# A change to a kernel

A Trainium2 kernel in raw Bass. Each change is traced through the code before it is run; then its result is given, and at the end why.

## The inputs

From the reference program:

~~~python
kernel_name = 'mk_dlrm_tower_d1_rec_r8_c3a659'
~~~

The reference program's inputs, by name, type and shape:

~~~text
dense_ctx: float32 [2048, 16]
ids: int32 [2048, 39]
tbl_0: float32 [1000, 16]
tbl_1: float32 [1250, 16]
tbl_2: float32 [12500, 16]
tbl_3: float32 [12500, 16]
tbl_4: float32 [125000, 16]
tbl_5: float32 [125000, 16]
tbl_6: float32 [1000, 16]
tbl_7: float32 [1000, 16]
tbl_8: float32 [1000, 16]
tbl_9: float32 [125000, 16]
tbl_10: float32 [125000, 16]
tbl_11: float32 [1250, 16]
tbl_12: float32 [1000, 16]
tbl_13: float32 [12500, 16]
tbl_14: float32 [1250, 16]
tbl_15: float32 [1250, 16]
tbl_16: float32 [12500, 16]
tbl_17: float32 [1000, 16]
tbl_18: float32 [1250, 16]
tbl_19: float32 [125000, 16]
tbl_20: float32 [1250, 16]
tbl_21: float32 [1000, 16]
tbl_22: float32 [125000, 16]
tbl_23: float32 [1000, 16]
tbl_24: float32 [125000, 16]
tbl_25: float32 [1000, 16]
tbl_26: float32 [1250, 16]
tbl_27: float32 [1000, 16]
tbl_28: float32 [1250, 16]
tbl_29: float32 [1250, 16]
tbl_30: float32 [1000, 16]
tbl_31: float32 [12500, 16]
tbl_32: float32 [125000, 16]
tbl_33: float32 [1250, 16]
tbl_34: float32 [125000, 16]
tbl_35: float32 [1250, 16]
tbl_36: float32 [1250, 16]
tbl_37: float32 [1000, 16]
tbl_38: float32 [1250, 16]
W_top1: float32 [272, 512]
b_top1: float32 [512]
W_top2: float32 [512, 256]
b_top2: float32 [256]
W_top3: float32 [256, 1]
L0_rec_W0: float32 [1521, 128]
L0_rec_W1: float32 [4992, 128]
~~~

## The kernel

This version passes the check below. Lines that stand in the diff are not repeated here, as marked.

~~~python
import numpy as np
import concourse.bass as bass
from concourse import mybir
from contextlib import ExitStack
F32, F32R, BF16, I32 = mybir.dt.float32, mybir.dt.float32r, mybir.dt.bfloat16, mybir.dt.int32
ACT, ALU = mybir.ActivationFunctionType, mybir.AluOpType
BATCH, FIELDS, DIM = 2048, 39, 16
OUT = 128
DENSE, HID1, HID2 = 16, 512, 256
P = 128
TILE = 128
SUPER = 256
CHUNK = 32
COLS = CHUNK * DIM
N_SUPER = BATCH // SUPER
CHUNKS = SUPER // CHUNK
TILE_CHUNKS = TILE // CHUNK
PARTS = 3
ROWS = PARTS * FIELDS
ROTATIONS = ((0, 1, 6, 31, 0), (0, 2, 12, 23, 13), (0, 3, 7, 22, 0))
SLOTS = 5
SLOT_DMAS = [16 * sum(r[u] > 0 for r in ROTATIONS) for u in range(SLOTS)]
SLOT_PAIRS = ((0, 1), (0, 2), (1, 2), (0, 3), (1, 3), (2, 3), (0, 4))
GROUPS = len(SLOT_PAIRS)
LAST, LAST_ROWS = GROUPS - 1, 2 * FIELDS
WEIGHTS = GROUPS + 1
SUBS = COLS // P
# ... lines 28 to 34 stand in the diff
MOMENTS_AT = 3
TURN_X1_AT = 1
# ... lines 37 to 68 stand in the diff
            return ctx.enter_context(nc.sbuf_tensor(name, shape, dt))
        def sem(name):
            return ctx.enter_context(nc.semaphore(name))
        w0_high = sb("w0_high", [ROWS, WEIGHTS, OUT], F32R)
        w0_low = sb("w0_low", [ROWS, WEIGHTS, OUT], F32R)
        w1_sb = sb("w1_sb", [OUT, FIELDS, OUT])
        top1a_sb = sb("top1a_sb", [P, 2, HID1])
        top2_sb = sb("top2_sb", [P, HID1 // P, HID2])
# ... lines 77 to 97 stand in the diff
        x1_turned = sb("x1_turned", [OUT, COLS])
        x1_sb = sb("x1_sb", [P, 2, SUBS * OUT])
        diag = sb("diag", [P, 2, SUBS, SUB_SAMPLES, MOMENTS])
        moments = sb("moments", [OUT, 2, MOMENTS, TILE])
        res_sb = sb("res_sb", [P, 2, SUPER])
        hid1_sb = sb("hid1_sb", [P, HID1 // P, SUPER])
        hid2_sb = sb("hid2_sb", [P, HID2 // P, SUPER])
        y_sb = sb("y_sb", [1, SUPER])
        waited = sb("waited", [1, 2])
        scratch = moments[:ROWS, 0].rearrange("p m b -> p (m b)")
# ... lines 108 to 113 stand in the diff
        cin2_ps = ctx.enter_context(nc.psum_tensor("cin2_ps", [OUT, TILE], F32))
# ... lines 115 to 136 stand in the diff
        cin1_done, x1_turn, x1_done = sem("cin1_done"), sem("x1_turn"), sem("x1_done")
        diag_sel, diag_done = sem("diag_sel"), sem("diag_done")
        mom_sum, mom_done = sem("mom_sum"), sem("mom_done")
        cin2_sum, res_done = sem("cin2_sum"), sem("res_done")
        hid1_sum, hid1_done = sem("hid1_sum"), sem("hid1_done")
        hid2_sum, hid2_done = sem("hid2_sum"), sem("hid2_done")
        y_sum, y_done, y_stored = sem("y_sum"), sem("y_done"), sem("y_stored")
        def at_least(eng, semaphore, value):
            if not isinstance(value, int) or value > 0:
                eng.wait_ge(semaphore, value)
        def over_superblocks(eng, one):
            one(0)
            with eng.Fori(1, N_SUPER - 1) as sb_i:
                one(sb_i)
# ... lines 151 to 156 stand in the diff
            if isinstance(s, int) and s == 0:
                return None
            return TOP_AT_LAST.get((k, g)) if is_last(s) else TOP_AT.get((k, g))
# ... lines 160 to 168 stand in the diff
                    for j in range(PARTS):
# ... lines 170 to 185 stand in the diff
            sp.dma_start(w1_sb[:, :, :], w1).then_inc(w1_loaded, 16)
            for dst, src in ((top1a_sb, w_top1a), (top2_sb, w_top2), (top3_sb, w_top3),
                             (bias1_sb, b_top1), (bias2_sb, b_top2)):
# ... lines 189 to 210 stand in the diff
            store_y(N_SUPER - 1)
            sp.wait_ge(y_stored, 16 * N_SUPER)
        @block.gpsimd
        def _(pool):
            nc.gpsimd.memset(diag[:, 0], 0.0).then_inc(ones_ready, 1)
            nc.gpsimd.memset(diag[:, 1], 0.0).then_inc(ones_ready, 1)
            def superblock(s, b):
                for t in range(2):
                    for f in range(FIELDS):
                        pool.indirect_dma_start(
                            out=emb[:, b, t, f * DIM:(f + 1) * DIM], out_offset=None, in_=tables[f],
                            in_offset=bass.IndirectOffsetOnAxis(ap=idx_sb[:, b, t, f:f + 1], axis=0),
                        ).then_inc(gathered[t], 16)
            def before_next(s):
# ... lines 225 to 231 stand in the diff
            pool.wait_ge(waited_ready, 1)
            pool.wait_ge(idx_ready, 1)
            superblock(0, 0)
            before_next(0)
            with pool.Fori(0, N_SUPER // 2 - 1) as pair:
                superblock(2 * pair + 1, 1)
                before_next(2 * pair + 1)
                superblock(2 * pair + 2, 0)
                before_next(2 * pair + 2)
# ... lines 241 to 267 stand in the diff
                at_least(act, pairs_used, n + 1 - GROUPS)
                nc.scalar.copy(pairs_high[:, g, :], pairs[:, bp, :]).then_inc(pairs_rounded, 1)
            def store_cin1(c, k):
                act.wait_ge(pairs_used, GROUPS * (c + 1))
                at_least(act, x1_turn, c)
                nc.scalar.copy(x1_turned[:, :], cin1_ps[k % 2][:, :]).then_inc(cin1_done, 1)
            def store_x1(c, k):
                act.wait_ge(x1_turn, c + 1)
                at_least(act, mom_sum, SUBS * (c - 1))
                nc.scalar.copy(x1_sb[:, k % 2, :], x1_ps[:, :]).then_inc(x1_done, 1)
            def store_moments(c, k, j):
                act.wait_ge(mom_sum, SUBS * c + j + 1)
                first = (k % TILE_CHUNKS * SUBS + j) * SUB_SAMPLES
                nc.scalar.copy(moments[:, k // TILE_CHUNKS, :, first:first + SUB_SAMPLES],
                               mom_ps[j % 2][:, :MOM].rearrange("p (b m) -> p m b", m=MOMENTS)).then_inc(mom_done, 1)
            def store_sums(s, t):
                act.wait_ge(mom_done, SUBS * TILE_CHUNKS * (2 * s + t + 1))
                nc.scalar.copy(res_sb[:, 0, t * TILE:(t + 1) * TILE], moments[:, t, FIELDS, :]).then_inc(res_done, 1)
            def store_cin2(s, t):
                act.wait_ge(cin2_sum, 2 * s + t + 1)
                nc.scalar.copy(res_sb[:, 1, t * TILE:(t + 1) * TILE], cin2_ps[:, :]).then_inc(res_done, 1)
            def hidden1(s, half, sums):
                act.wait_ge(hid1_sum, 2 * s + half + 1)
                for j in range(2):
                    o = 2 * half + j
                    nc.scalar.activation(hid1_sb[:, o, :], sums[j], ACT.Relu,
                                         bias=bias1_sb[:, o:o + 1]).then_inc(hid1_done, 1)
            def hidden2(s, sums):
                act.wait_ge(hid2_sum, s + 1)
                for j in range(HID2 // P):
                    nc.scalar.activation(hid2_sb[:, j, :], sums[j], ACT.Relu,
                                         bias=bias2_sb[:, j:j + 1]).then_inc(hid2_done, 1)
            def store_result(s):
                act.wait_ge(y_sum, s + 1)
                at_least(act, y_stored, 16 * s)
                nc.scalar.copy(y_sb[:, :], top_ps[0:1, 0, :]).then_inc(y_done, 1)
            TOP_STEPS = [lambda s: hidden1(s, 0, top_halves), lambda s: hidden1(s, 1, top_halves),
                         lambda s: hidden2(s, top_halves), store_result]
            def superblock(s):
                first = isinstance(s, int) and s == 0
# ... lines 308 to 314 stand in the diff
                    if before:
# ... lines 316 to 338 stand in the diff
                        store_sums(s - 1, 1)
                        store_cin2(s - 1, 1)
                    if k == 2 * TILE_CHUNKS - 1:
                        store_sums(s, 0)
                        store_cin2(s, 0)
            act.wait_ge(dense_loaded, 32)
            nc.scalar.copy(dense_parts[:, 0, :], dense_raw).then_inc(dense_split, 1)
            act.wait_ge(dense_split, 2)
            nc.scalar.copy(dense_parts[:, 1, :], dense_rest).then_inc(dense_split, 1)
            act.wait_ge(w0_ready, 1)
# ... lines 349 to 362 stand in the diff
            over_superblocks(act, superblock)
            c = N_SUPER * CHUNKS - 1
            store_cin1(c, CHUNKS - 1)
            store_x1(c, CHUNKS - 1)
            for j in range(SUBS):
                store_moments(c, CHUNKS - 1, j)
            store_sums(N_SUPER - 1, 1)
            store_cin2(N_SUPER - 1, 1)
            hidden1(N_SUPER - 1, 0, end_hidden1[:2])
            hidden1(N_SUPER - 1, 1, end_hidden1[2:])
            hidden2(N_SUPER - 1, end_hidden2)
# ... lines 374 to 395 stand in the diff
                dve.wait_ge(pairs_rounded, n + 1)
                at_least(dve, pairs_used, n + 1 - GROUPS)
                nc.vector.tensor_tensor(pairs_low[:r, g, :], pairs[:r, bp, :], pairs_high[:r, g, :].bitcast(F32),
                                        ALU.subtract).then_inc(pairs_split, 1)
            def fill_diagonal(c, k):
                dve.wait_ge(diag_sel, c + 1)
                at_least(dve, mom_sum, SUBS * (c - 1))
                fields = misc_ps[:, :SUBS * FIELDS].rearrange("p (j m) -> p j m", m=FIELDS)
                shape = [P, SUBS, SUB_SAMPLES, FIELDS]
                nc.vector.tensor_tensor(
                    diag[:, k % 2, :, :, 0:FIELDS], fields.unsqueeze(2).to_broadcast(shape),
                    mask_sb[:, :].unsqueeze(1).unsqueeze(3).to_broadcast(shape), ALU.mult,
                ).then_inc(diag_done, 1)
            def take_indices(s, b):
                nc.vector.tensor_copy(idx_sb[:, b], ids_sb[:, bass.ds(2 * s, 2), :]).then_inc(idx_ready, 1)
            dve.wait_ge(ids_loaded, 16)
# ... lines 412 to 418 stand in the diff
            dve.wait_ge(dense_split, 1)
            nc.vector.tensor_tensor(dense_rest, dense_raw, dense_parts[:, 0, :], ALU.subtract).then_inc(dense_split, 1)
            dve.wait_ge(dense_split, 3)
            nc.vector.tensor_tensor(dense_parts[:, 2, :], dense_rest, dense_parts[:, 1, :], ALU.subtract).then_inc(dense_split, 1)
            dve.wait_ge(pair_loaded, 16)
            nc.vector.tensor_tensor(w0_sb[:, :, :], pair_raw[:, :, 0, :], pair_raw[:, :, 1, :], ALU.add).then_inc(w0_ready, 1)
# ... lines 425 to 437 stand in the diff
                        if g >= LOW_LAG:
# ... lines 439 to 450 stand in the diff
                        take_indices(s + 2, s % 2)
            over_superblocks(dve, superblock)
            for g in range(GROUPS - LOW_LAG, GROUPS):
                low_pairs(N_SUPER * CHUNKS - 1, CHUNKS - 1, g)
# ... lines 455 to 476 stand in the diff
                if g == 0:
                    at_least(pe, cin1_done, c - 1)
                if g == LAST:
                    mm(cin1_ps[k % 2][:, :], w0_low[:, LAST, :], pairs_high[:, g, :], start=False, stop=False)
                    pe.wait_ge(high_copied, 16 * (c + 1))
                    last = mm(cin1_ps[k % 2][:, :], w0_low[:, LAST + 1, :], pairs_low[:, g, :], start=False, stop=True)
                else:
                    mm(cin1_ps[k % 2][:, :], w0_high[:, g, :], pairs_high[:, g, :], start=(g == 0), stop=False)
                    mm(cin1_ps[k % 2][:, :], w0_low[:, g, :], pairs_high[:, g, :], start=False, stop=False)
                    last = mm(cin1_ps[k % 2][:, :], w0_high[:, g, :], pairs_low[:, g, :], start=False, stop=False)
                last.then_inc(pairs_used, 1)
            def turn_x1(c):
                pe.wait_ge(cin1_done, c + 1)
# ... lines 490 to 496 stand in the diff
                    pe.wait_ge(x1_done, c + 1)
                    pe.wait_ge(diag_done, c + 1)
                at_least(pe, mom_done, SUBS * c + j - 1)
                mm(mom_ps[j % 2][:, :MOM], x1_sb[:, k % 2, j * OUT:(j + 1) * OUT], diag[:, k % 2, j, :, :],
                   start=True, stop=True).then_inc(mom_sum, 1)
            def cin2(s, t, fields):
                for m in fields:
                    if m == 0:
                        pe.wait_ge(mom_done, SUBS * TILE_CHUNKS * (2 * s + t + 1))
                        at_least(pe, res_done, 2 * (2 * s + t))
                    last = mm(cin2_ps[:, :], w1_sb[:, m, :], moments[:, t, m, :], start=(m == 0), stop=(m == FIELDS - 1))
                    if m == FIELDS - 1:
                        last.then_inc(cin2_sum, 1)
            def hidden1(s, half):
                if half:
                    pe.wait_ge(hid1_done, 4 * s + 2)
                else:
                    pe.wait_ge(res_done, 4 * (s + 1))
                    at_least(pe, y_done, s)
                for j in range(2):
                    o = (2 * half + j) * P
                    for i in range(2):
                        mm(top_ps[:, j, :], top1a_sb[:, i, o:o + P], res_sb[:, i, :], start=(i == 0), stop=False)
                    last = mm(top_ps[:, j, :], dense_sb[:, BATCH + o:BATCH + o + P],
                              dense_sb[:, bass.ds(s * SUPER, SUPER)], start=False, stop=True)
                last.then_inc(hid1_sum, 1)
            def hidden2(s):
                pe.wait_ge(hid1_done, 4 * (s + 1))
                for j in range(HID2 // P):
                    for i in range(HID1 // P):
                        last = mm(top_ps[:, j, :], top2_sb[:, i, j * P:(j + 1) * P], hid1_sb[:, i, :],
                                  start=(i == 0), stop=(i == HID1 // P - 1))
                last.then_inc(hid2_sum, 1)
            def result(s):
                pe.wait_ge(hid2_done, 2 * (s + 1))
                for i in range(HID2 // P):
                    last = mm(top_ps[0:1, 0, :], top3_sb[:, i:i + 1], hid2_sb[:, i, :],
# ... lines 534 to 547 stand in the diff
            pe.wait_ge(top_loaded, 5 * 16)
            pe.wait_ge(dense_ready, 2 * 16 * len(DENSE_PAIRS))
            def shared_use(s, k, use):
                first, last = isinstance(s, int) and s == 0, is_last(s)
                uses = [u for _, u in shared_uses(k, first, last)]
                c = CHUNKS * s + k
# ... lines 554 to 578 stand in the diff
                    c = CHUNKS * s + k
                    before = not (first and k == 0)
                    uses = dict(shared_uses(k, first, is_last(s)))
                    for g in range(GROUPS):
# ... lines 583 to 588 stand in the diff
                            sum_moments(c - 1, (k - 1) % CHUNKS, g - MOMENTS_AT)
                        slot = (k % TILE_CHUNKS - 1) * GROUPS + g - CIN2_AT
                        if slot >= 0 and not (first and k < TILE_CHUNKS):
                            fields = range(slot * CIN2_STEP, min(FIELDS, (slot + 1) * CIN2_STEP))
                            if k < TILE_CHUNKS:
                                cin2(s - 1, 1, fields)
                            else:
                                cin2(s, 0, fields)
                        if top_step(s, k, g) is not None:
                            TOP_STEPS[top_step(s, k, g)](s - 1)
            over_superblocks(pe, superblock)
            c = N_SUPER * CHUNKS - 1
            turn_x1(c)
            for j in range(SUBS):
                sum_moments(c, CHUNKS - 1, j)
            end = N_SUPER - 1
            pe.wait_ge(y_done, end)
            for o in range(HID1 // P):
                mm(end_hidden1[o], dense_sb[:, BATCH + o * P:BATCH + (o + 1) * P],
                   dense_sb[:, end * SUPER:BATCH], start=True, stop=False)
            cin2(end, 1, range(FIELDS))
            for i in range(2):
                pe.wait_ge(res_done, 4 * end + 3 + i)
                for o in range(HID1 // P):
                    last = mm(end_hidden1[o], top1a_sb[:, i, o * P:(o + 1) * P], res_sb[:, i, :],
                              start=False, stop=(i == 1))
                    if i == 1 and o % 2:
                        last.then_inc(hid1_sum, 1)
            for i in range(HID1 // P):
                pe.wait_ge(hid1_done, 4 * end + i + 1)
                for j in range(HID2 // P):
                    last = mm(end_hidden2[j], top2_sb[:, i, j * P:(j + 1) * P], hid1_sb[:, i, :],
# ... lines 621 to 629 stand in the diff
    a, b = np.array(SLOT_PAIRS).T
    first, second = turn[:, a], turn[:, b]
    repeated = np.where(j == PARTS - 1, ROTATIONS[1][SLOTS - 1], second[:, LAST])
    x = (m[:, None] + np.c_[first, first[:, LAST]]) % FIELDS
    y = (m[:, None] + np.c_[second, repeated]) % FIELDS
    return x * FIELDS + y, y * FIELDS + x, x == y
def kernel(**inputs):
    import concourse.bacc as bacc
    from concourse.bass_utils import run_bass_kernel_spmd
    a = {k: np.ascontiguousarray(v) for k, v in inputs.items()}
    w0, rows = a["L0_rec_W0"], pair_rows()
    pair_w = np.stack([w0[rows[0]], w0[rows[1]]], axis=2)
    pair_w[rows[2], 1] = 0
    arrays = {
        "dense_t": a["dense_ctx"].T,
        "ids": np.pad(a["ids"], ((0, SUPER), (0, 0))).reshape(-1, TILE, FIELDS).transpose(1, 0, 2),
        **{f"tbl_{f}": a[f"tbl_{f}"] for f in range(FIELDS)},
        "pair_w": pair_w,
        "w1": a["L0_rec_W1"].reshape(FIELDS, OUT, OUT).transpose(1, 0, 2),
        "w_top1a": a["W_top1"][:2 * P].reshape(2, P, HID1).transpose(1, 0, 2),
        "w_top1b": a["W_top1"][2 * P:],
        "b_top1": a["b_top1"].reshape(HID1 // P, P).T,
# ... lines 652 to 658 stand in the diff
    arrays = {f"in_{k}": np.ascontiguousarray(v) for k, v in arrays.items()}
    nc = bacc.Bacc("TRN2", target_bir_lowering=False, num_devices=1)
    ap = {k[3:]: nc.dram_tensor(k, v.shape, mybir.dt.from_np(v.dtype), kind="ExternalInput").ap()
          for k, v in arrays.items()}
# ... lines 663 to 668 stand in the diff
~~~

## The check

Each version is built for the chip and then run in the instruction-level simulator with its race detector on. The run must end, and the outputs must be finite and agree with the reference within bounds. A version can fail by a data race, a semaphore race, a deadlock, NaN or inf, wrong values, a read of memory that it has not written, or a refusal by the build. The simulator fills memory that was never written with NaN and refuses most reads of bytes that still belong to an earlier tile.

## Change 1, to the kernel above

~~~diff
--- before.py
+++ after.py
@@ -28,7 +28,8 @@
 SUB_SAMPLES = P // DIM
 DENSE_PAIRS = ((0, 0), (0, 1), (1, 0), (0, 2), (2, 0), (1, 1), (1, 2), (2, 1))
 MOMENTS = FIELDS + 1
-TURN = DIM // 2
+TURN = 4
+QUARTERS = DIM // TURN
 PAIR_BUFS = 4
 HIGH_AHEAD = 4
 LOW_LAG = 2
@@ -37,32 +38,33 @@
 DIAG_AT, DIAG_EARLY = 6, 4
 TOP_AT = {(4, 1): 0, (4, 4): 1, (CHUNKS, 1): 2, (CHUNKS, 5): 3}
 TOP_AT_LAST = {(4, 1): 0, (4, 4): 1, (6, 1): 2, (6, 5): 3}
+TURNS_AT = 3
+REPEAT_AT = 6
 CIN2_AT = 1
 CIN2_STEP = -(-FIELDS // (GROUPS * (TILE_CHUNKS - 1) - CIN2_AT))
 GATHERED = FIELDS * 16
 def in_first_tile(k, start):
     return start and k < TILE_CHUNKS
-def split_at(k, start, what):
-    if in_first_tile(k, start):
-        steps = {"high": (2, 0), "rest": (2, 5), "middle": (2, 3), "low": (3, 1)}
-    else:
-        steps = {"high": (1, 3), "rest": (2, 1), "middle": (1, 5), "low": (2, 3)}
-    chunk, group = steps[what]
-    return group if k % TILE_CHUNKS == chunk else None
 def shared_uses(k, start, last):
     at = k % TILE_CHUNKS
     if in_first_tile(k, start):
-        uses = {2: [(1, "diag")], 3: [(0, "turn0"), (1, "turn1"), (2, "base1"), (3, "diag"), (5, "base2")]}.get(at)
-    else:
-        uses = {2: [(0, "diag"), (3, "turn0"), (5, "turn1"), (6, "base2")]}.get(at)
-    uses = uses or [(1, "diag"), (4, "base2")]
+        if at == 3:
+            return [(0, "turn0"), (1, "turn1"), (2, "turn2"), (3, "turn3"), (4, "diag")]
+    elif at == 2:
+        turns = [] if last and k >= TILE_CHUNKS else [(g, f"turn{g - TURNS_AT}") for g in range(TURNS_AT, GROUPS)]
+        return [(0, "diag")] + turns
+    return [(1, "diag")]
+def taken(k, g, start, last):
+    quarter = g - (3 if in_first_tile(k, start) else 0)
+    return quarter if k % TILE_CHUNKS == 2 and 0 <= quarter < QUARTERS and not (last and k >= TILE_CHUNKS) else None
+def rotated(k, start, last):
     if last and k >= CHUNKS - 2:
-        uses = [u for u in uses if "base" not in u[1]]
-    if last and k >= TILE_CHUNKS:
-        uses = [u for u in uses if "turn" not in u[1]]
-    return uses
+        return []
+    if in_first_tile(k, start) and k >= 2:
+        return [[], [1, 2]][k - 2]
+    return [2]
 def tower(nc, dense_t, ids, tables, pair_w, w1, w_top1a, w_top1b, b_top1, w_top2, b_top2, w_top3,
-          select_const, ident_const, mask_const, out):
+          ident_const, mask_const, out):
     ctx = ExitStack()
     with ctx:
         def sb(name, shape, dt=F32):
@@ -77,21 +79,15 @@
         top3_sb = sb("top3_sb", [P, HID2 // P])
         bias1_sb = sb("bias1_sb", [P, HID1 // P])
         bias2_sb = sb("bias2_sb", [P, HID2 // P])
-        dense_parts = sb("dense_parts", [DENSE, PARTS, BATCH + HID1], BF16)
         dense_sb = sb("dense_sb", [P, BATCH + HID1], BF16)
-        select_raw = sb("select_raw", [ROWS, ROWS])
-        select_sb = sb("select_sb", [ROWS, ROWS], BF16)
-        ident_raw = sb("ident_raw", [P, P])
-        ident_sb = sb("ident_sb", [P, P], BF16)
-        ident_f32 = ident_raw
+        ident_sb = sb("ident_sb", [P, P])
         mask_sb = sb("mask_sb", [P, SUB_SAMPLES])
         ids_sb = sb("ids_sb", [P, 2 * N_SUPER + 2, FIELDS], I32)
         idx_sb = sb("idx_sb", [P, 2, 2, FIELDS], I32)
         emb = sb("emb", [P, 2, 2, FIELDS * DIM])
-        rest = sb("rest", [P, FIELDS * DIM])
-        parts = sb("parts", [P, PARTS, FIELDS * DIM], BF16)
-        cols = sb("cols", [ROWS, 2, TILE * DIM], BF16)
-        slots = sb("slots", [ROWS, 2, SLOTS, COLS])
+        rows = sb("rows", [P, DIM, PARTS, FIELDS])
+        cols = sb("cols", [ROWS, 2, TILE * DIM])
+        slots = sb("slots", [ROWS, 2, SLOTS - 1, COLS])
         pairs = sb("pairs", [ROWS, PAIR_BUFS, COLS])
         pairs_high = sb("pairs_high", [ROWS, GROUPS, COLS], F32R)
         pairs_low = sb("pairs_low", [ROWS, GROUPS, COLS], F32R)
@@ -108,6 +104,8 @@
         pair_raw = scratch[:, :WEIGHTS * 2 * OUT].rearrange("p (g x o) -> p g x o", g=WEIGHTS, x=2)
         dense_raw, dense_rest = (moments[:DENSE, 1].rearrange("p m b -> p (m b)")[:, i * (BATCH + HID1):
                                  (i + 1) * (BATCH + HID1)] for i in range(2))
+        dense_parts = cols[:DENSE].rearrange("p t c -> p (t c)").bitcast(BF16)[:, :PARTS * (BATCH + HID1)].rearrange(
+            "p (a c) -> p a c", a=PARTS)
         w0_sb = scratch[:, WEIGHTS * 2 * OUT:WEIGHTS * 3 * OUT].rearrange("p (g o) -> p g o", g=WEIGHTS)
         cin1_ps = [ctx.enter_context(nc.psum_tensor(f"cin1_ps{i}", [OUT, COLS], F32)) for i in range(2)]
         x1_ps = ctx.enter_context(nc.psum_tensor("x1_ps", [P, SUBS * OUT], F32))
@@ -115,22 +113,21 @@
         mom_ps = [ctx.enter_context(nc.psum_tensor(f"mom_ps{i}", [P, 512], F32)) for i in range(2)]
         misc_ps = ctx.enter_context(nc.psum_tensor("misc_ps", [P, 512], F32))
         top_ps = ctx.enter_context(nc.psum_tensor("top_ps", [P, 2, SUPER], F32))
-        turn_ps = misc_ps[:, :].bitcast(BF16).rearrange("p (d b) -> p d b", b=TILE)
+        turn_ps = misc_ps[:, :].rearrange("p (d b) -> p d b", b=TILE)
         MOM = SUB_SAMPLES * MOMENTS
         top_halves = [top_ps[:, j, :] for j in range(2)]
         end_hidden1 = [top_ps[:, 0, :], cin1_ps[0][:, :SUPER], cin1_ps[1][:, :SUPER], x1_ps[:, :SUPER]]
         end_hidden2 = [mom[:, :SUPER] for mom in mom_ps]
         ids_loaded, idx_ready = sem("ids_loaded"), sem("idx_ready")
         gathered = [sem(f"gathered{t}") for t in range(2)]
-        sel_loaded, pair_loaded, w1_loaded, top_loaded = (
-            sem("sel_loaded"), sem("pair_loaded"), sem("w1_loaded"), sem("top_loaded"))
+        const_loaded, pair_loaded, w1_loaded, top_loaded = (
+            sem("const_loaded"), sem("pair_loaded"), sem("w1_loaded"), sem("top_loaded"))
         waited_ready = sem("waited_ready")
         dense_loaded, dense_split, dense_ready = sem("dense_loaded"), sem("dense_split"), sem("dense_ready")
-        const_ready, ones_ready, w0_ready = sem("const_ready"), sem("ones_ready"), sem("w0_ready")
-        high_done, rest_done, middle_done, split_done = (
-            sem("high_done"), sem("rest_done"), sem("middle_done"), sem("split_done"))
+        ones_ready, w0_ready = sem("ones_ready"), sem("w0_ready")
+        rows_done = sem("rows_done")
         turned, cols_done = sem("turned"), sem("cols_done")
-        base_sel, base_done, base_repeated = sem("base_sel"), sem("base_done"), sem("base_repeated")
+        base_repeated = sem("base_repeated")
         slot_loaded = [[sem(f"slot_loaded{b}_{u}") for u in range(SLOTS)] for b in range(2)]
         pairs_done, pairs_used = sem("pairs_done"), sem("pairs_used")
         pairs_rounded, pairs_split, high_copied = sem("pairs_rounded"), sem("pairs_split"), sem("high_copied")
@@ -151,6 +148,11 @@
             one(N_SUPER - 1)
         def is_last(s):
             return isinstance(s, int) and s == N_SUPER - 1
+        def base_of(k):
+            first = k % TILE_CHUNKS * COLS
+            return cols[:, k // TILE_CHUNKS % 2, first:first + COLS]
+        def cols_of(s, k):
+            return QUARTERS * (2 * s + k // TILE_CHUNKS + 1)
         def chunk_range(s):
             return range(0 if isinstance(s, int) and s == 0 else 1, CHUNKS if is_last(s) else CHUNKS + 1)
         def top_step(s, k, g):
@@ -160,9 +162,10 @@
         block = ctx.enter_context(nc.Block())
         @block.sync
         def _(sp):
-            def rotate(c, k):
-                sp.wait_ge(base_done, c + 1)
-                b = k % 2
+            def rotate(s, k):
+                c, b = CHUNKS * s + k, k % 2
+                sp.wait_ge(cols_done, cols_of(s, k))
+                at_least(sp, pairs_done, GROUPS * (c - 1))
                 for u in range(1, SLOTS):
                     if u == SLOTS - 1:
                         sp.wait_ge(base_repeated, c + 1)
@@ -170,16 +173,15 @@
                         r = ROTATIONS[j][u]
                         if r == 0:
                             continue
-                        sp.dma_start(slots[j * FIELDS:(j + 1) * FIELDS, b, u, :],
-                                     slots[r:r + FIELDS, b, 0, :]).then_inc(slot_loaded[b][u], 16)
+                        sp.dma_start(slots[j * FIELDS:(j + 1) * FIELDS, b, u - 1, :],
+                                     base_of(k)[r:r + FIELDS, :]).then_inc(slot_loaded[b][u], 16)
             def repeat_high(c):
                 sp.wait_ge(pairs_rounded, GROUPS * (c + 1))
                 sp.dma_start(pairs_low[LAST_ROWS:ROWS, LAST, :].bitcast(F32),
                              pairs_high[FIELDS:LAST_ROWS, LAST, :].bitcast(F32)).then_inc(high_copied, 16)
             sp.dma_start(ids_sb[:, :, :], ids).then_inc(ids_loaded, 16)
-            sp.dma_start(select_raw[:, :], select_const).then_inc(sel_loaded, 16)
-            sp.dma_start(ident_raw[:, :], ident_const).then_inc(sel_loaded, 16)
-            sp.dma_start(mask_sb[:, :], mask_const).then_inc(sel_loaded, 16)
+            sp.dma_start(ident_sb[:, :], ident_const).then_inc(const_loaded, 16)
+            sp.dma_start(mask_sb[:, :], mask_const).then_inc(const_loaded, 16)
             sp.dma_start(pair_raw[:, :, :, :], pair_w).then_inc(pair_loaded, 16)
             sp.dma_start(dense_raw[:, :BATCH], dense_t).then_inc(dense_loaded, 16)
             sp.dma_start(dense_raw[:, BATCH:], w_top1b).then_inc(dense_loaded, 16)
@@ -189,22 +191,21 @@
                 sp.dma_start(dst.ap(), src).then_inc(top_loaded, 16)
             sp.wait_ge(dense_split, 4)
             for i, (part, weight_part) in enumerate(DENSE_PAIRS):
-                rows = dense_sb[i * DENSE:(i + 1) * DENSE, :]
-                sp.dma_start(rows[:, :BATCH], dense_parts[:, part, :BATCH]).then_inc(dense_ready, 16)
-                sp.dma_start(rows[:, BATCH:], dense_parts[:, weight_part, BATCH:]).then_inc(dense_ready, 16)
+                block_rows = dense_sb[i * DENSE:(i + 1) * DENSE, :]
+                sp.dma_start(block_rows[:, :BATCH], dense_parts[:, part, :BATCH]).then_inc(dense_ready, 16)
+                sp.dma_start(block_rows[:, BATCH:], dense_parts[:, weight_part, BATCH:]).then_inc(dense_ready, 16)
             def store_y(s):
                 at_least(sp, y_done, s + 1)
                 sp.dma_start(out[bass.ds(s * SUPER, SUPER), :].rearrange("b o -> o b"),
                              y_sb[:, :]).then_inc(y_stored, 16)
             rotate(0, 0)
-            rotate(1, 1)
+            rotate(0, 1)
             def superblock(s):
                 start = isinstance(s, int) and s == 0
                 for k in chunk_range(s):
                     repeat_high(CHUNKS * s + k)
-                    for use in dict(shared_uses(k, start, is_last(s))).values():
-                        if "base" in use:
-                            rotate(CHUNKS * s + k + int(use[-1]), k + int(use[-1]))
+                    for ahead in rotated(k, start, is_last(s)):
+                        rotate(s, k + ahead)
                 if not start:
                     store_y(s - 1)
             over_superblocks(sp, superblock)
@@ -225,7 +226,7 @@
                 for t in range(2):
                     pool.wait_ge(gathered[t], GATHERED * (s + 1))
                 pool.wait_ge(idx_ready, s + 2)
-                at_least(pool, rest_done, 2 * s)
+                at_least(pool, rows_done, 2 * QUARTERS * s)
                 pool.wait_ge(waited_ready, s + 1)
                 nc.gpsimd.tensor_tensor(waited[:, 1:2], waited[:, 0:1], waited[:, 0:1], ALU.add).then_inc(waited_ready, 1)
             nc.gpsimd.memset(waited[:, :], 0.0).then_inc(waited_ready, 1)
@@ -241,27 +242,22 @@
             superblock(N_SUPER - 1, 1)
         @block.scalar
         def _(act):
-            act.wait_ge(sel_loaded, 48)
-            nc.scalar.copy(select_sb[:, :], select_raw[:, :]).then_inc(const_ready, 1)
-            nc.scalar.copy(ident_sb[:, :], ident_raw[:, :]).then_inc(const_ready, 1)
-            def high_part(s, t):
+            def repeat_rows(s, t, quarter):
                 act.wait_ge(gathered[t], GATHERED * (s + 1))
-                at_least(act, turned, 2 * (2 * s + t))
-                nc.scalar.copy(parts[:, 0, :], emb[:, s % 2, t, :]).then_inc(high_done, 1)
-            def middle_part(s, t):
-                act.wait_ge(rest_done, 2 * s + t + 1)
-                nc.scalar.copy(parts[:, 1, :], rest[:, :]).then_inc(middle_done, 1)
-            def store_cols(s, t, half):
-                act.wait_ge(turned, 2 * (2 * s + t) + half + 1)
-                dst = cols[:, t, :].rearrange("p (b d) -> p b d", d=DIM)[:, :, half * TURN:(half + 1) * TURN]
+                at_least(act, turned, QUARTERS * (2 * s + t - 1) + quarter + 1)
+                by_dim = emb[:, s % 2, t, :].rearrange("p (m d) -> p d m", d=DIM)[:, quarter * TURN:(quarter + 1) * TURN]
+                nc.scalar.copy(rows[:, quarter * TURN:(quarter + 1) * TURN],
+                               by_dim.unsqueeze(2).to_broadcast([P, TURN, PARTS, FIELDS])).then_inc(rows_done, 1)
+            def store_cols(s, t, quarter):
+                tile = 2 * s + t
+                act.wait_ge(turned, QUARTERS * tile + quarter + 1)
+                at_least(act, pairs_done, GROUPS * TILE_CHUNKS * (tile - 1))
+                dst = cols[:, t, :].rearrange("p (b d) -> p b d", d=DIM)[:, :, quarter * TURN:(quarter + 1) * TURN]
                 nc.scalar.copy(dst, turn_ps[:ROWS].rearrange("p d b -> p b d")).then_inc(cols_done, 1)
-            def store_base(c, k):
-                act.wait_ge(base_sel, c + 1)
-                at_least(act, pairs_done, GROUPS * (c - 1))
-                nc.scalar.copy(slots[:, k % 2, 0, :], misc_ps[:ROWS, :]).then_inc(base_done, 1)
-            def repeat_base(c, k):
-                act.wait_ge(base_done, c + 1)
-                nc.scalar.copy(slots[:, k % 2, SLOTS - 1, :], slots[:, k % 2, 0, :]).then_inc(base_repeated, 1)
+            def repeat_base(s, k):
+                act.wait_ge(cols_done, cols_of(s, k))
+                at_least(act, pairs_done, GROUPS * (CHUNKS * s + k - 1))
+                nc.scalar.copy(slots[:, k % 2, SLOTS - 2, :], base_of(k)).then_inc(base_repeated, 1)
             def round_pairs(c, k, g):
                 n, bp = GROUPS * c + g, (GROUPS * k + g) % PAIR_BUFS
                 act.wait_ge(pairs_done, n + 1)
@@ -308,7 +304,6 @@
                 for k in chunk_range(s):
                     c = CHUNKS * s + k
                     before = not (first and k == 0)
-                    split = not (is_last(s) and k >= TILE_CHUNKS)
                     s_t, t = s + (k // TILE_CHUNKS + 1) // 2, (k // TILE_CHUNKS + 1) % 2
                     uses = dict(shared_uses(k, first, is_last(s)))
                     k1 = (k - 1) % CHUNKS
@@ -316,23 +311,21 @@
                         store_cin1(c - 1, k1)
                     for g in range(GROUPS):
                         use = uses.get(g)
-                        if use in ("base1", "base2"):
-                            store_base(c + int(use[-1]), k + int(use[-1]))
-                        elif use in ("turn0", "turn1"):
+                        if use and "turn" in use:
                             store_cols(s_t, t, int(use[-1]))
                         ka, ga = divmod(GROUPS * k + g + HIGH_AHEAD, GROUPS)
                         if not (is_last(s) and ka == CHUNKS):
                             round_pairs(CHUNKS * s + ka, ka, ga)
-                        if use in ("base1", "base2"):
-                            repeat_base(c + int(use[-1]), k + int(use[-1]))
+                        if g == REPEAT_AT:
+                            for ahead in rotated(k, first, is_last(s)):
+                                repeat_base(s, k + ahead)
                         if g == TURN_X1_AT and before:
                             store_x1(c - 1, k1)
+                        quarter = taken(k, g, first, is_last(s))
+                        if quarter is not None:
+                            repeat_rows(s_t, t, quarter)
                         if g >= MOMENTS_AT and before:
                             store_moments(c - 1, k1, g - MOMENTS_AT)
-                        if split and g == split_at(k, first, "high"):
-                            high_part(s_t, t)
-                        if split and g == split_at(k, first, "middle"):
-                            middle_part(s_t, t)
                         if top_step(s, k, g) is not None:
                             TOP_STEPS[top_step(s, k, g)](s - 1)
                     if k == TILE_CHUNKS - 1 and not first:
@@ -349,14 +342,13 @@
             nc.scalar.copy(w0_high[:, :, :], w0_sb[:, :, :]).then_inc(w0_ready, 1)
             act.wait_ge(w0_ready, 3)
             nc.scalar.copy(w0_low[:LAST_ROWS, LAST:, :], w0_high[:LAST_ROWS, LAST:, :]).then_inc(w0_ready, 1)
-            high_part(0, 0)
-            middle_part(0, 0)
-            store_cols(0, 0, 0)
-            store_cols(0, 0, 1)
-            store_base(0, 0)
+            for quarter in range(QUARTERS):
+                repeat_rows(0, 0, quarter)
+            act.wait_ge(dense_ready, 2 * 16 * len(DENSE_PAIRS))
+            for quarter in range(QUARTERS):
+                store_cols(0, 0, quarter)
             repeat_base(0, 0)
-            store_base(1, 1)
-            repeat_base(1, 1)
+            repeat_base(0, 1)
             for g in range(HIGH_AHEAD):
                 round_pairs(0, 0, g)
             act.wait_ge(top_loaded, 5 * 16)
@@ -374,22 +366,17 @@
             store_result(N_SUPER - 1)
         @block.vector
         def _(dve):
-            def rest_part(s, t):
-                dve.wait_ge(high_done, 2 * s + t + 1)
-                nc.vector.tensor_tensor(rest[:, :], emb[:, s % 2, t, :], parts[:, 0, :], ALU.subtract).then_inc(rest_done, 1)
-            def low_part(s, t):
-                dve.wait_ge(middle_done, 2 * s + t + 1)
-                nc.vector.tensor_tensor(parts[:, 2, :], rest[:, :], parts[:, 1, :], ALU.subtract).then_inc(split_done, 1)
             def multiply(s, k, g):
                 c = CHUNKS * s + k
                 n, nk = GROUPS * c + g, GROUPS * k + g
                 a, b = SLOT_PAIRS[g]
+                slot = [base_of(k)] + [slots[:, k % 2, u, :] for u in range(SLOTS - 1)]
                 if g == 0:
-                    dve.wait_ge(base_done, c + 1)
+                    dve.wait_ge(cols_done, cols_of(s, k))
                 if a == 0:
                     dve.wait_ge(slot_loaded[k % 2][b], SLOT_DMAS[b] * (CHUNKS // 2 * s + k // 2 + 1))
                 at_least(dve, pairs_split, n + 1 - PAIR_BUFS)
-                nc.vector.tensor_tensor(pairs[:, nk % PAIR_BUFS, :], slots[:, k % 2, a, :], slots[:, k % 2, b, :],
+                nc.vector.tensor_tensor(pairs[:, nk % PAIR_BUFS, :], slot[a], slot[b],
                                         ALU.mult).then_inc(pairs_done, 1)
             def low_pairs(c, k, g):
                 n, bp, r = GROUPS * c + g, (GROUPS * k + g) % PAIR_BUFS, LAST_ROWS if g == LAST else ROWS
@@ -412,7 +399,7 @@
             take_indices(0, 0)
             take_indices(1, 1)
             dve.wait_ge(ones_ready, 2)
-            dve.wait_ge(sel_loaded, 48)
+            dve.wait_ge(const_loaded, 32)
             for b in range(2):
                 nc.vector.tensor_copy(diag[:, b, :, :, FIELDS],
                                       mask_sb[:, :].unsqueeze(1).to_broadcast([P, SUBS, SUB_SAMPLES])).then_inc(ones_ready, 1)
@@ -425,13 +412,9 @@
             dve.wait_ge(w0_ready, 2)
             nc.vector.tensor_tensor(w0_low[:, :, :], w0_sb[:, :, :], w0_high[:, :, :].bitcast(F32),
                                     ALU.subtract).then_inc(w0_ready, 1)
-            rest_part(0, 0)
-            low_part(0, 0)
             def superblock(s):
                 first = isinstance(s, int) and s == 0
                 for k in chunk_range(s):
-                    split = not (is_last(s) and k >= TILE_CHUNKS)
-                    s_t, t = s + (k // TILE_CHUNKS + 1) // 2, (k // TILE_CHUNKS + 1) % 2
                     c = CHUNKS * s + k
                     for g in range(GROUPS):
                         multiply(s, k, g)
@@ -439,12 +422,8 @@
                             low_pairs(c, k, g - LOW_LAG)
                         elif not (first and k == 0):
                             low_pairs(c - 1, (k - 1) % CHUNKS, GROUPS + g - LOW_LAG)
-                        if split and g == split_at(k, first, "rest"):
-                            rest_part(s_t, t)
                         if g == (DIAG_EARLY if k % TILE_CHUNKS == 2 else DIAG_AT):
                             fill_diagonal(c, k)
-                        if split and g == split_at(k, first, "low"):
-                            low_part(s_t, t)
                     if k == 3 and not is_last(s):
                         for tile in range(2):
                             dve.wait_ge(gathered[tile], GATHERED * (s + 1))
@@ -455,22 +434,16 @@
         @block.tensor
         def _(pe):
             mm = nc.tensor.matmul
-            def turn(s, t, half):
-                pe.wait_ge(split_done, 2 * s + t + 1)
-                by_dim = parts[:, :, :].rearrange("p a (m d) -> p d (a m)", d=DIM)
+            def turn(tile, quarter):
+                pe.wait_ge(rows_done, QUARTERS * tile + quarter + 1)
                 for i in range(TURN):
-                    last = nc.tensor.transpose(turn_ps[:ROWS, i, :], by_dim[:, half * TURN + i, :], ident_sb[:, :])
+                    last = nc.tensor.transpose(turn_ps[:ROWS, i, :],
+                                               rows[:, quarter * TURN + i].rearrange("p a m -> p (a m)"), ident_sb[:, :])
                 last.then_inc(turned, 1)
-            def column_range(k):
-                first = k % TILE_CHUNKS * COLS
-                return cols[:, k // TILE_CHUNKS % 2, first:first + COLS]
-            def select_base(c, k):
-                mm(misc_ps[:ROWS, :], select_sb[:, :], column_range(k),
-                   start=True, stop=True).then_inc(base_sel, 1)
-            def select_diagonal(k):
+            def turn_diagonal(k):
                 for j in range(SUBS):
-                    last = mm(misc_ps[:, j * FIELDS:(j + 1) * FIELDS], column_range(k)[:, j * P:(j + 1) * P],
-                              select_sb[:, 0:FIELDS], start=True, stop=True)
+                    last = nc.tensor.transpose(misc_ps[:, j * FIELDS:(j + 1) * FIELDS],
+                                               base_of(k)[:FIELDS, j * P:(j + 1) * P], ident_sb[:FIELDS, :FIELDS])
                 last.then_inc(diag_sel, 1)
             def cin1(c, k, g):
                 pe.wait_ge(pairs_split, GROUPS * c + g + 1)
@@ -490,7 +463,7 @@
                 at_least(pe, x1_done, c)
                 for j in range(SUBS):
                     last = nc.tensor.transpose(x1_ps[:, j * OUT:(j + 1) * OUT], x1_turned[:, j * P:(j + 1) * P],
-                                               ident_f32[:, :])
+                                               ident_sb[:, :])
                 last.then_inc(x1_turn, 1)
             def sum_moments(c, k, j):
                 if j == 0:
@@ -534,14 +507,10 @@
                               start=(i == 0), stop=(i == HID2 // P - 1))
                 last.then_inc(y_sum, 1)
             TOP_STEPS = [lambda s: hidden1(s, 0), lambda s: hidden1(s, 1), hidden2, result]
-            pe.wait_ge(const_ready, 2)
-            turn(0, 0, 0)
-            pe.wait_ge(cols_done, 1)
-            turn(0, 0, 1)
-            pe.wait_ge(cols_done, 2)
-            select_base(0, 0)
-            pe.wait_ge(base_done, 1)
-            select_base(1, 1)
+            pe.wait_ge(const_loaded, 32)
+            for quarter in range(QUARTERS):
+                at_least(pe, cols_done, quarter)
+                turn(0, quarter)
             pe.wait_ge(w0_ready, 4)
             pe.wait_ge(ones_ready, 4)
             pe.wait_ge(w1_loaded, 16)
@@ -554,25 +523,15 @@
                 if use != uses[0]:
                     prior, kp = uses[uses.index(use) - 1], k
                 elif first and k == 0:
-                    prior, kp = "base2", -1
+                    prior, kp = "turn3", -1
                 else:
                     prior, kp = shared_uses((k - 1) % CHUNKS, first, last and k > 0)[-1][1], k - 1
-                if "base" in prior:
-                    pe.wait_ge(base_done, c - k + kp + int(prior[-1]) + 1)
-                elif prior == "diag":
+                if prior == "diag":
                     pe.wait_ge(diag_done, c - k + kp + 1)
                 else:
-                    pe.wait_ge(cols_done, 2 * (2 * s + kp // TILE_CHUNKS + 1) + int(prior[-1]) + 1)
-                if "base" in use:
-                    ahead = k + int(use[-1])
-                    if ahead % TILE_CHUNKS == 0:
-                        pe.wait_ge(cols_done, 2 * (2 * s + ahead // TILE_CHUNKS + 1))
-                    select_base(c - k + ahead, ahead % CHUNKS)
-                elif use == "diag":
-                    select_diagonal(k)
-                else:
-                    tile = k // TILE_CHUNKS + 1
-                    turn(s + tile // 2, tile % 2, int(use[-1]))
+                    pe.wait_ge(cols_done, QUARTERS * (2 * s + kp // TILE_CHUNKS + 1) + int(prior[-1]) + 1)
+                if use != "diag":
+                    turn(2 * s + k // TILE_CHUNKS + 1, int(use[-1]))
             def superblock(s):
                 first = isinstance(s, int) and s == 0
                 for k in chunk_range(s):
@@ -583,6 +542,8 @@
                         if g in uses:
                             shared_use(s, k, uses[g])
                         cin1(c, k, g)
+                        if uses.get(g) == "diag":
+                            turn_diagonal(k)
                         if g == TURN_X1_AT and before:
                             turn_x1(c - 1)
                         if g >= MOMENTS_AT and before:
@@ -621,9 +582,6 @@
                               start=(i == 0), stop=(i == HID1 // P - 1))
             last.then_inc(hid2_sum, 1)
             result(end)
-def select_constant():
-    rows = np.arange(ROWS) % FIELDS
-    return (rows[:, None] == rows[None, :]).astype(np.float32)
 def pair_rows():
     j, m = np.divmod(np.arange(ROWS), FIELDS)
     turn = np.array(ROTATIONS)[j]
@@ -652,7 +610,6 @@
         "w_top2": a["W_top2"].reshape(HID1 // P, P, HID2).transpose(1, 0, 2),
         "b_top2": a["b_top2"].reshape(HID2 // P, P).T,
         "w_top3": a["W_top3"][:, 0].reshape(HID2 // P, P).T,
-        "select_const": select_constant(),
         "ident_const": np.eye(P, dtype=np.float32),
         "mask_const": (np.arange(P)[:, None] // DIM == np.arange(SUB_SAMPLES)).astype(np.float32),
     }
@@ -663,6 +620,6 @@
     out = nc.dram_tensor("out_y", (BATCH, 1), F32, kind="ExternalOutput").ap()
     tower(nc, ap["dense_t"], ap["ids"], [ap[f"tbl_{f}"] for f in range(FIELDS)], ap["pair_w"], ap["w1"],
           ap["w_top1a"], ap["w_top1b"], ap["b_top1"], ap["w_top2"], ap["b_top2"], ap["w_top3"],
-          ap["select_const"], ap["ident_const"], ap["mask_const"], out)
+          ap["ident_const"], ap["mask_const"], out)
     r = run_bass_kernel_spmd(nc, [arrays], core_ids=[0])
     return r.results[0]["out_y"]
~~~

### Trace

1. The diff, in order:
 - Constants: TURN 8→4, QUARTERS=4, TURNS_AT=3, REPEAT_AT=6. `split_at` goes; `shared_uses` is rewritten, and `taken` and `rotated` are new.
 - Buffers: `select_*`, `ident_raw`, `rest`, `parts` and the standalone `dense_parts` go. `ident_sb` becomes fp32, `rows` [128,16,3,39] is new, `cols` becomes fp32, and `slots` has 4 entries. `dense_parts` becomes a bf16 view of `cols[:16]`.
 - PSUM: `turn_ps` is an fp32 view of `misc_ps`, 4x128.
 - Semaphores: `const_loaded` and `rows_done` are new; `sel_loaded`, `const_ready`, `high/rest/middle/split_done`, `base_sel` and `base_done` go.
 - SP: `rotate` reads `base_of(k)`. Pool waits on `rows_done`.
 - ACT: `repeat_rows`, `store_cols` per quarter, `repeat_base` from cols.
 - DVE: slot 0 is `base_of(k)`; the split work goes.
 - PE: fp32 `turn`, `turn_diagonal` after `cin1`, new waits in `shared_use`. The host drops `select_const`.

2. Space per partition. Removed: 15360+468+234+256+2496+3744+4096 = 26654 B. Added: 8192 (cols) + 7488 (rows) = 15680 B. The total shrinks.

3. Shapes.
 - `by_dim` is [128,4,39], broadcast to [128,4,3,39]; its destination is `rows[:, 4q:4q+4]`, the same shape with three free dims.
 - `turn` input is [128,117] and its output `turn_ps[:117,i,:]` is [117,128] with a 128x128 identity. Four outputs of 128 fp32 fill one 2 KiB bank.
 - `turn_diagonal`: input [39,128], identity [39,39], output [128,39]; four reach column 156. Data and identity are both fp32, as in the x1 transposes.
 - Row a*39+m of `cols` holds field m in all three copies, which is what the selecting matmul produced. `base_of(k)[r:r+39]` reaches at most row 70.

4. Does the `dense_parts` view collide with `cols`? It needs 3*2560 = 7680 bf16 of the 8192 available. ACT's first `cols` write follows `act.wait_ge(dense_ready, 2 * 16 * len(DENSE_PAIRS))` = 256, the full sum of 16 DMAs. Those are issued after `dense_split` 4, hence after DVE's reads of parts 0 and 1. The loads and splits need nothing from `store_cols`. That wait closes the overlap without a cycle.

5. `rows` reuse. Tile T quarter q waits `turned` >= 4(T-1)+q+1. T=0 gives -3..0, all skipped. T=1, q=0 gives 1; T=15, q=3 gives 60. Each is the turn that last read that quarter. PE waits `rows_done` >= 4T+q+1. For `emb`, Pool's wait is 8s: all eight quarter copies of each superblock through s-1, whose buffer superblock s+1 takes over. Ordered.

6. `cols` reuse. `store_cols` waits `pairs_done` >= 28(T-1), so the chunks of tile T-2 are multiplied. T=2 gives 28, chunks 0..3. The rotation DMAs reading those columns also finished, because DVE waited on `slot_loaded` for b=1..4 first. PE's diagonal reads of tile T-2 precede turn T in PE order, matmuls complete in program order, and ACT waits `turned`. `repeat_base` is earlier on ACT and is also ordered through `base_repeated`, SP and DVE.

7. Slots. `rotate` writes index u-1; `repeat_base` writes index 3, which is `slot[4]`. SP waits `base_repeated` >= c+1 before its u=4 DMA over rows 39..77. SLOT_DMAS is 48,48,48,16 for u=1..4. The guard `pairs_done` >= 7(c-1) frees the buffer of chunk c-2 and also places its `slot_loaded` waits before new increments. Slot order: chunks 0,1 up front; k=0→2, 1→3, 2→none, 3→4,5, 4→6, …, 8→10; superblock 1 with k=1→11. The last superblock stops at k=5→7. Each chunk appears once, matching the counts.

8. Who owns `misc_ps`? Start: `turn(0,q)` waits `cols_done` >= q. At k=0 the prior is turn3 with kp=-1: 4*(0-1+1)+4 = 4. First tile, k=3: turn0 waits `diag_done` 3, turns 1..3 wait `cols_done` 5..7, diag waits 8. Middle, s=3, k=2: diag waits `diag_done` 26 and turn0 waits 27; at k=3 the prior turn3 gives 4*7+4 = 32, tiles 0..7. At k=6, turn0 is tile 8, and k=7 waits 36. The last superblock has no turns at k=6, so k=7 waits its diag. Moving `turn_diagonal` after `cin1` keeps the guard before both, and `cin1`'s `pairs_split` wait makes `cols` ready through DVE's `cols_done` wait.

9. Is there a cycle at the first tile's k=3? ACT (3,0) waits `turned` 5. PE gets there after `cin1(2,6)`, needing DVE (3,1) and `repeat_high(2)`; pair (2,6) was rounded at ACT (2,2). PE also needs rows quarter 0 from ACT (2,3) and `diag_done` 3 from DVE (2,4). ACT (3,1) needs PE past `cin1(3,0)`, split at DVE (3,2); ACT (3,2) and (3,3) follow likewise. At (3,3) ACT runs `store_cols` 3 first, then rounds (4,0), whose multiply needs `cols_done` 8. The order is the required one.

10. Can the diagonal at (3,4) block? DVE fills at g=6, but `low_pairs(3,4)` precedes it in the same trip. It releases `cin1(3,4)` and then `turn_diagonal`. Pair (3,4) was rounded at ACT (3,0). Closed.

11. ACT (3,6) rounds (4,3) before `repeat_base(0,4)`. Multiply (4,3) uses slots 0 and 3. SP issues u=1,2,3 before waiting for `base_repeated` 5. `rotate(0,4)` needs `cols_done` 8 from ACT (3,3) and 21 pairs. Then `repeat_base` runs for chunks 4 and 5, the latter needing 28 pairs, which DVE (3,6) supplies. SP finishes and the u=4 pair follows.

12. Steady k=2: ACT rounds (2,6) at g=2. That multiply sits past DVE's fill at g=4, which needs `turn_diagonal` at PE g=0 after `cin1(2,0)`, split at DVE g=2. PE turn0 at g=3 waits that fill; ACT copied rows quarter 0 at g=0. ACT g=4 needs `cin1(2,3)`, split at DVE g=5; g=5 needs split (2,4) at g=6; g=6 needs split (2,5) at DVE (3,0). Their rounds are at ACT (1,6), (2,0) and (2,1). Rounding (3,0)..(3,3) uses slots rotated from k=1. SP `rotate(s,4)` waits for ACT (2,6) with `repeat_high` already issued, so `cin1(2,6)` is free. No cycle.

13. Leftovers: `const_loaded` totals 32 from two DMAs, as DVE and PE wait. No printed line uses a removed semaphore or buffer. The `rows` local in SP was renamed. `tower` and its call both drop one argument. Gather waits for tile 2s+2 use GATHERED*(s+2), issued by Pool after `before_next(s)`, whose inputs come from earlier work.

14. No fault follows from these steps. The riskiest new access is the fp32 `cols` buffer, shared with `dense_parts` and read directly by DMA, DVE, ACT and PE. The `dense_ready` wait, `at_least(act, pairs_done, GROUPS * TILE_CHUNKS * (tile - 1))` and, for PE's reads, ACT's wait on `turned` close it. The forecast is a pass, with residual doubt about the tight interleaving of ACT, PE and SP.

Verdict before the run: it passes the check (chance of passing: 88 in 100).

### Result

The version passed the check.

## Why change 1 passed

A near version deadlocked:

~~~text
DeadlockException: Deadlock detected!
simulate(): machine quiescent with 21 timeline(s) still parked — deadlock:
  Core 0: DVE waits for SP, SP waits for ACT, ACT waits for DVE.
  The program has branches, so an instruction said to be still to come may never run.
  Core 0: DVE is stuck at I-3120 (EventSemaphore, just before kernel.py:379): slot_loaded1_1 (Sem124) is 0 and must be >= 48. SP I-95 (DMACopy, kernel.py:176) would add 16, but comes 1 instruction after I-94, where SP is stuck; 35 more instructions would add to it.
  Core 0: SP is stuck at I-94 (EventS
~~~

From that version to this one:

~~~diff
--- before.py
+++ after.py
@@ -200,5 +200,5 @@
                              y_sb[:, :]).then_inc(y_stored, 16)
             rotate(0, 0)
-            rotate(1, 1)
+            rotate(0, 1)
             def superblock(s):
                 start = isinstance(s, int) and s == 0
~~~

The easiest place to break was the changed meaning of the first argument of `rotate`. It used to be the chunk number. It is now the superblock, from which `c, b = CHUNKS * s + k, k % 2` and `cols_of(s, k)` are computed. The startup line `rotate(0, 1)` gives c = 1 and `cols_done` >= 4, which the four startup `store_cols` calls supply, so SP can load buffer 1 for chunk 1.

The near version keeps `rotate(1, 1)`. Under the new signature that is c = 9 and `cols_done` >= 4*(2+0+1) = 12. Only tile 0 has been stored at startup, so `cols_done` is 4. SP parks there: the message puts it at I-94 and has it waiting for ACT, the engine that raises `cols_done`, though it breaks off before naming the semaphore. DVE finishes the 7 pairs of chunk 0, then waits in `multiply(0, 1, 0)` for `slot_loaded1_1` >= 48. The message shows it at 0, with I-95 as a DMA that would add to it. ACT then has no eighth pair to round and stores no further columns. That is the printed circle: DVE on SP, SP on ACT, ACT on DVE. The rule comes from the code: SP issues in order, so a wait on a later tile blocks the copies that the current chunk needs.

On a chip. No chip run of this version is shown, and a pass in the simulator leaves that open.

The trace in hindsight. The forecast was right. Step 7 decided it: it listed "chunks 0,1 up front" and followed the rotations to chunk 11 and to the last superblock. It did not work out the arguments of `rotate(0, 1)` under the new signature, the point where the near version fails. Step 3's "reaches at most row 70" is a loose bound, not a fault: the largest shift is 31, so the rows are 31 to 69 and the slice ends at 70. The pass settles the doubt in step 14 about the interleaving of ACT, PE and SP, in the simulator only. No deciding step rested on left-out lines.

To carry over. When a helper's argument changes from a global chunk number to a superblock, recompute at every call, startup ones included, the wait values that it produces, and check that each can be met by work that does not depend on anything issued behind that wait.
